# Staggered layout narrowed from the last channel pair to the last channel, with the prologue and the Vector, Scalar and Pool instruction order rearranged

A Trainium2 kernel in raw Bass, reviewed for correctness before it was run.

## The reference

~~~python
import numpy as np
import jax
import jax.numpy as jnp
def _softmax(x, axis=-1):
    return jax.nn.softmax(x, axis=axis)
def _gelu(x):
    return jax.nn.gelu(x, approximate=True)
def _silu(x):
    return jax.nn.silu(x)
def _sigmoid(x):
    return jax.nn.sigmoid(x)
def _layernorm(x, axis=-1, eps=1e-5):
    m = jnp.mean(x, axis=axis, keepdims=True)
    v = jnp.var(x, axis=axis, keepdims=True)
    return (x - m) / jnp.sqrt(v + eps)
def _scatter_add(tgt, idx, src, axis=0):
    return tgt.at[idx].add(src)
def _segment_sum(src, seg, n):
    return jax.ops.segment_sum(src, seg, n)
kernel_name = 'mk_conv_preact_d1_conv_nchw256_e9570a'
def setup_inputs(seed: int = 0):
    np.random.seed(seed)
    _w = jnp.asarray
    def _rec_inputs():
        import jax
        import jax.numpy as jnp
        _gk = jax.random.key(seed)
        x = -7.109e-05 + 0.9999 * jax.random.normal(jax.random.fold_in(_gk, 1), (16, 256, 128, 128), jnp.float32)
        return x
    x = _rec_inputs()
    def _L0_conv_setup():
        import jax, jax.numpy as jnp
        import numpy as np
        POS_IDX = np.array([0, 2, 4, 10, 14, 20, 22, 24])
        NEG_IDX = np.array([6, 7, 8, 11, 13, 16, 17, 18])
        def _build_rpdc_kernel(weight):
            C = weight.shape[0]
            w = weight.reshape(C, 1, 9)
            tap = w[:, :, 1:]
            buf = jnp.zeros((C, 1, 25), dtype=weight.dtype)
            buf = buf.at[:, :, POS_IDX].set(tap)
            buf = buf.at[:, :, NEG_IDX].set(-tap)
            return buf.reshape(C, 1, 5, 5)
        key = jax.random.key(seed)
        kx, kw = jax.random.split(key)
        x = jax.random.normal(kx, (16, 256, 128, 128), dtype=jnp.float32)
        weight = jax.random.normal(kw, (256, 1, 3, 3), dtype=jnp.float32) * 0.1
        return {'x': x, 'weight': weight}
    _L0_conv_all = _L0_conv_setup()
    _L0_conv_in = {k: v for k, v in _L0_conv_all.items() if k in ('weight', )}
    del _L0_conv_all
    return {
        "x": x,
        "L0_conv_weight": _L0_conv_in["weight"],
    }
def reference(x, L0_conv_weight):
    import jax
    import jax.numpy as jnp
    def _L0_conv_ref(x, weight):
        import jax, jax.numpy as jnp
        import numpy as np
        POS_IDX = np.array([0, 2, 4, 10, 14, 20, 22, 24])
        NEG_IDX = np.array([6, 7, 8, 11, 13, 16, 17, 18])
        def _build_rpdc_kernel(weight):
            C = weight.shape[0]
            w = weight.reshape(C, 1, 9)
            tap = w[:, :, 1:]
            buf = jnp.zeros((C, 1, 25), dtype=weight.dtype)
            buf = buf.at[:, :, POS_IDX].set(tap)
            buf = buf.at[:, :, NEG_IDX].set(-tap)
            return buf.reshape(C, 1, 5, 5)
        C = weight.shape[0]
        kernel = _build_rpdc_kernel(weight)
        return jax.lax.conv_general_dilated(x, kernel, window_strides=(1, 1), padding=[(2, 2), (2, 2)], rhs_dilation=(1, 1), dimension_numbers=('NCHW', 'OIHW', 'NCHW'), feature_group_count=C)
    def _gn(v, G=32, eps=1e-5):
        B_, C_, H_, W_ = v.shape
        g = v.reshape(B_, G, C_ // G, H_, W_)
        m = jnp.mean(g, axis=(2, 3, 4), keepdims=True)
        s = jnp.var(g, axis=(2, 3, 4), keepdims=True)
        return ((g - m) / jnp.sqrt(s + eps)).reshape(v.shape)
    def _ln_c(v, eps=1e-6):
        m = jnp.mean(v, axis=1, keepdims=True)
        s = jnp.var(v, axis=1, keepdims=True)
        return (v - m) / jnp.sqrt(s + eps)
    def _ln_t(v, eps=1e-5):
        m = jnp.mean(v, axis=-1, keepdims=True)
        s = jnp.var(v, axis=-1, keepdims=True)
        return (v - m) / jnp.sqrt(s + eps)
    def _to_tokens(v):
        B_, C_, H_, W_ = v.shape
        return v.reshape(B_, C_, H_ * W_).transpose(0, 2, 1)
    def _from_tokens(t, like):
        B_, C_, H_, W_ = like.shape
        return t.transpose(0, 2, 1).reshape(B_, C_, H_, W_)
    x = x + _L0_conv_ref(_gn(x), L0_conv_weight)
    return x
_drawn_inputs = setup_inputs
def setup_inputs(seed=0):
    import zlib
    import numpy as np
    out = dict(_drawn_inputs(seed))
    spreads = {}
    factors = {}
    for name, (base, spread) in spreads.items():
        noise = np.random.default_rng([zlib.crc32(name.encode()), seed]).standard_normal(out[name].shape)
        drawn = base * np.exp(spread * noise) if base else spread * noise
        out[name] = jnp.asarray(drawn.astype(out[name].dtype))
    for name, factor in factors.items():
        out[name] = (out[name] * factor).astype(out[name].dtype)
    return out
~~~

## The kernel before

This version passed the check below.

~~~python
from contextlib import ExitStack
import numpy as np
import concourse.bass as bass
from concourse import mybir
F32 = mybir.dt.float32
F32R = mybir.dt.float32r
ALU = mybir.AluOpType
ACT = mybir.ActivationFunctionType
P = 128
BLK = 32
QR = P // BLK
HALO = 2
OUTW = BLK - 2 * HALO
TAPS = 8
PERIOD = 5
DH = 5
DIAGS = DH + QR - 1
CG = 8
QB = 4
SLOTS = 4
PAIRS = CG // 2
RING = 4
AHEAD = 3
STAGGERED = PAIRS - 1
SLOT_BUFFER = [0, 1, 0, 2]
REUSE = [2, PAIRS, 2, PAIRS]
BANKS = 2
EPS = 1e-5
POS = [0, 2, 4, 10, 14, 20, 22, 24]
NEG = [6, 7, 8, 11, 13, 16, 17, 18]
SCALE_STEPS = ["inverse", "square", "ratio", "scale"]
def after(t, step):
    return t * len(SCALE_STEPS) + (SCALE_STEPS.index(step) + 1)
def preact_conv(nc, x, taps, tap_select, band_mask, out):
    B, C, H, W = x.shape
    G = C // CG
    assert H == P and B // QB == SLOTS
    NBLK = -(-W // OUTW)
    WP = NBLK * OUTW
    GAP = WP - W
    ROWS = QB * NBLK
    IS = BLK + 2
    HALF = ROWS // 2 * BLK
    REPS = -(-OUTW // PERIOD)
    NJ = DH * PERIOD
    N_ALL = CG * H * W
    x_q = x.rearrange("(k b) (g c) (i q) w -> g k b q i c w", b=QB, c=CG, q=QR)
    out_q = out.rearrange("(k b) (g c) (i q) w -> g k b q i c w", b=QB, c=CG, q=QR)
    with ExitStack() as ctx:
        def sb(name, shape, dt=F32):
            return ctx.enter_context(nc.sbuf_tensor(name, shape, dt))
        def sem(name):
            return ctx.enter_context(nc.semaphore(name))
        SLOT = CG * QB * WP + 2 * HALO
        xt = sb("xt", [P, SLOTS, SLOT])
        patches = sb("patches", [P, max(SLOT_BUFFER) + 1, 2 * ROWS, IS])
        hi = sb("hi", [P, RING, 2 * ROWS, IS], F32R)
        lo = sb("lo", [P, RING, 2 * ROWS, IS], F32R)
        z = sb("z", [P, 2, QB, CG // 2 * NBLK, BLK])
        bands = sb("bands", [P, CG, 2, 3 * QR, BLK], F32R)
        periods = sb("periods", [P, C, NJ])
        per_hi = sb("per_hi", [P, CG, DIAGS * PERIOD], F32R)
        per_lo = sb("per_lo", [P, CG, DIAGS * PERIOD], F32R)
        mask = sb("mask", [P, REPS * PERIOD])
        ones = sb("ones", [P, P])
        eps = sb("eps", [P, 1])
        sum_x = sb("sum_x", [P, 2, QB])
        sum_d2 = sb("sum_d2", [P, 2, QB])
        mean = sb("mean", [P, SLOTS, QB])
        var = sb("var", [P, QB])
        root = sb("root", [P, QB])
        inverse = sb("inverse", [P, QB])
        square = sb("square", [P, QB])
        ratio = sb("ratio", [P, QB])
        spare = sb("spare", [P, 1])
        scale = sb("scale", [P, SLOTS, QB])
        scratch = xt[0:TAPS, SLOTS - 2:SLOTS].rearrange("p k n -> p (k n)")
        select_t = scratch[:, 0:NJ * P].rearrange("t (j k) -> t j k", j=NJ)
        taps_t = scratch[:, NJ * P:NJ * P + C]
        conv = ctx.enter_context(nc.psum_tensor("conv", [P, BANKS, 2, 512], F32))
        mean_ps = ctx.enter_context(nc.psum_tensor("mean_ps", [P, 512], F32))
        var_ps = ctx.enter_context(nc.psum_tensor("var_ps", [P, 512], F32))
        unused = ctx.enter_context(nc.psum_tensor("unused", [P, CG, W], F32))
        loaded = [sem(f"loaded{k}") for k in range(SLOTS)]
        stored = sem("stored")
        consts_in = sem("consts_in")
        ones_set = sem("ones_set")
        zeros_set = sem("zeros_set")
        period_made = sem("period_made")
        period_kept = sem("period_kept")
        per_hi_made = sem("per_hi_made")
        per_lo_made = sem("per_lo_made")
        band_made = sem("band_made")
        sum_made = sem("sum_made")
        d2_made = sem("d2_made")
        mean_summed = sem("mean_summed")
        d2_summed = sem("d2_summed")
        mean_made = sem("mean_made")
        root_made = sem("root_made")
        scale_step = sem("scale_step")
        border_set = sem("border_set")
        patches_made = sem("patches_made")
        ends_set = sem("ends_set")
        hi_made = sem("hi_made")
        lo_made = sem("lo_made")
        conv_made = sem("conv_made")
        bank_free = sem("bank_free")
        added = sem("added")
        def x_cols(k, first, n):
            at = xt[:, k, HALO + first:HALO + first + 1]
            return bass.AP(tensor=at.tensor, offset=at.offset, ap=[at.ap[0], [CG * WP, QB], [WP, CG], [1, n]])
        def slot_image(k, b):
            return x_cols(k, 0, W)[:, b]
        def bands_of(c, part):
            e = 0 if c // 2 == STAGGERED else QR - HALO
            return bands[:, c, part, e:e + DIAGS, 0:REPS * PERIOD].rearrange("p e (a r) -> p e a r", r=PERIOD)
        def repeated(v):
            return v.rearrange("p (e r) -> p e r", r=PERIOD).unsqueeze(2).broadcast_to([P, DIAGS, REPS, PERIOD])
        def mask_of():
            return mask[:, :].rearrange("p (a r) -> p a r", r=PERIOD).unsqueeze(1)\
                .broadcast_to([P, DIAGS, REPS, PERIOD])
        def per_parts():
            for q in range(QR):
                for channels, e in ((slice(0, 2 * STAGGERED), q), (slice(2 * STAGGERED, CG), (q + HALO) % QR)):
                    yield slice(q * BLK, (q + 1) * BLK), channels, slice(e * PERIOD, e * PERIOD + NJ)
        PER_PARTS = 2 * QR
        periods_g = periods[:, :, :].rearrange("p (g c) j -> p g c j", c=CG)
        block = ctx.enter_context(nc.Block())
        @block.sync
        def _(sp):
            def load(g, k):
                for b in range(QB):
                    for q in range(QR):
                        sp.dma_start(slot_image(k, b)[q * BLK:(q + 1) * BLK], x_q[g, k, b, q])\
                            .then_inc(loaded[k], 16)
            def store(g, k):
                t = g * SLOTS + k
                for b in range(QB):
                    sp.wait_ge(added, (t * 2 + 1) * QB + b + 1)
                    for q in range(QR):
                        sp.dma_start(out_q[g, k, b, q], slot_image(k, b)[q * BLK:(q + 1) * BLK])\
                            .then_inc(stored, 16)
                sp.wait_ge(stored, (t * 16 + 16) * QB * QR)
            sp.dma_start(select_t, tap_select).then_inc(consts_in, 16)
            sp.dma_start(taps_t, taps).then_inc(consts_in, 16)
            sp.dma_start(mask[:, :], band_mask).then_inc(consts_in, 16)
            for k in range(SLOTS):
                if k == SLOTS - 2:
                    sp.wait_ge(period_made, NJ)
                load(0, k)
            with sp.Fori(0, G - 1) as g:
                for k in range(SLOTS):
                    store(g, k)
                    load(g + 1, k)
            for k in range(SLOTS):
                store(G - 1, k)
        @block.tensor
        def _(pe):
            pe.wait_ge(consts_in, 48)
            for j in range(NJ):
                if j >= 2 * BANKS:
                    pe.wait_ge(period_kept, j - 2 * BANKS + 1)
                nc.tensor.matmul(conv[:, j // 2 % BANKS, j % 2, 0:C], select_t[:, j, :], taps_t,
                                 start=True, stop=True).then_inc(period_made, 1)
            pe.wait_ge(ones_set, 2)
            def mean_sum(t, k):
                pe.wait_ge(sum_made, t * QB + QB)
                nc.tensor.matmul(mean_ps[:, 0:QB], ones[:, :], sum_x[:, k % 2, :], start=True, stop=True)\
                    .then_inc(mean_summed, 1)
            def d2_sum(t, k):
                pe.wait_ge(d2_made, t * QB + QB)
                nc.tensor.matmul(var_ps[:, 0:QB], ones[:, :], sum_d2[:, k % 2, :], start=True, stop=True)\
                    .then_inc(d2_summed, 1)
            def quads(g, first, last):
                for k in range(SLOTS):
                    t = g * SLOTS + k
                    for c in range(CG):
                        if k == 0:
                            pe.wait_ge(band_made, (g * CG + c + 1) * 2)
                        if c % 2 == 0:
                            pe.wait_ge(lo_made, t * PAIRS + c // 2 + 1)
                        pe.wait_ge(bank_free, t * CG + c + 1)
                        if c // 2 == STAGGERED:
                            windows = [(0, 1), (QR, 0)]
                        else:
                            windows = [(0, 2), (QR, 1), (2 * QR, 0)]
                        products = [(*window, *parts) for window in windows
                                    for parts in ((0, hi), (0, lo), (1, hi))]
                        for n, (e, place, part, moving) in enumerate(products):
                            pair = moving[:, (k * PAIRS + c // 2) % RING].rearrange("p (b n) i -> p b n i", b=QB)
                            for half in range(2):
                                mm = nc.tensor.matmul(
                                    conv[:, c % BANKS, half, 0:HALF],
                                    bands[:, c, part, e:e + QR, :],
                                    pair[:, half * (QB // 2):(half + 1) * (QB // 2),
                                         c % 2 * NBLK:(c % 2 + 1) * NBLK, place:place + BLK],
                                    start=(n == 0), stop=(n == len(products) - 1))
                        mm.then_inc(conv_made, 1)
                        if c == 0:
                            d2_sum(t, k)
                        if c == 0 and not (last and k + 1 >= SLOTS):
                            mean_sum(t + 1, k + 1)
            mean_sum(0, 0)
            quads(0, True, False)
            with pe.Fori(1, G - 1) as g:
                quads(g, False, False)
            quads(G - 1, False, True)
        @block.scalar
        def _(act):
            def sums(t, g, k, images):
                act.wait_ge(loaded[k % SLOTS], (g * 16 + 16) * QB * QR)
                for b in images:
                    if b > 0:
                        act.wait_ge(sum_made, t * QB + b)
                    elif not isinstance(t, int) or t > 0:
                        act.wait_ge(d2_made, t * QB)
                    nc.scalar.activation(unused[:, :, :], slot_image(k % SLOTS, b), ACT.Identity,
                                         accum_out=sum_x[:, k % 2, b:b + 1]).then_inc(sum_made, 1)
            def make_mean(t, k):
                act.wait_ge(mean_summed, t + 1)
                nc.scalar.activation(mean[:, k % SLOTS, :], mean_ps[:, 0:QB], ACT.Identity, scale=1.0 / N_ALL)\
                    .then_inc(mean_made, 1)
            def set_border(t, k):
                act.wait_ge(mean_made, t + 1)
                m = mean[:, k % SLOTS, :].unsqueeze(2).unsqueeze(3)
                nc.scalar.activation(x_cols(k % SLOTS, W, GAP), m.broadcast_to([P, QB, CG, GAP]), ACT.Identity)\
                    .then_inc(border_set, 1)
                act.wait_ge(border_set, t * 2 + 1)
                nc.scalar.activation(x_cols(k % SLOTS, -HALO, HALO)[:, :, 0:1], m.broadcast_to([P, QB, 1, HALO]),
                                     ACT.Identity).then_inc(border_set, 1)
            def squares(t, k, images):
                act.wait_ge(mean_made, t + 1)
                for b in images:
                    if b > 0:
                        act.wait_ge(d2_made, t * QB + b)
                    nc.scalar.activation(unused[:, :, :], slot_image(k % SLOTS, b), ACT.Square,
                                         bias=mean[:, k % SLOTS, b:b + 1], scale=-1.0,
                                         accum_out=sum_d2[:, k % 2, b:b + 1]).then_inc(d2_made, 1)
            def take_root(t, first):
                act.wait_ge(d2_summed, t + 1)
                if not first:
                    act.wait_ge(scale_step, after(t - 1, "scale"))
                nc.scalar.activation(var[:, :], var_ps[:, 0:QB], ACT.Identity, bias=eps[:, :], scale=1.0 / N_ALL)\
                    .then_inc(root_made, 1)
                nc.scalar.activation(root[:, :], var_ps[:, 0:QB], ACT.Sqrt, bias=eps[:, :], scale=1.0 / N_ALL)\
                    .then_inc(root_made, 1)
            def ends(n, p, k, quad):
                if not isinstance(n, int) or n >= REUSE[p]:
                    act.wait_ge(lo_made, n - REUSE[p] + 1)
                act.wait_ge(mean_made, quad + 1)
                m = mean[:, k % SLOTS, :].unsqueeze(2).unsqueeze(3).broadcast_to([P, QB, 2 * NBLK, 2])
                v = patches[:, SLOT_BUFFER[p]].rearrange("p (b n) i -> p b n i", b=QB)
                if p != STAGGERED:
                    nc.scalar.activation(v[:, :, :, 0:IS:IS - 1], m, ACT.Identity).then_inc(ends_set, 1)
                else:
                    for part, place in ((slice(0, HALO * BLK), BLK), (slice(HALO * BLK, P), 0)):
                        nc.scalar.activation(v[part, :, :, place:place + 1], m[part, :, :, 0:1], ACT.Identity)\
                            .then_inc(ends_set, 1)
            def split_hi(n, slot, quad):
                p = slot % PAIRS
                if p in (0, 1, STAGGERED):
                    ends(n, p, slot // PAIRS, quad)
                    act.wait_ge(ends_set, quad * 4 + p + 1)
                act.wait_ge(patches_made, n + 1)
                if not isinstance(n, int) or n >= RING:
                    act.wait_ge(bank_free, (n - RING) * 2 + 2 + BANKS)
                used = BLK + 1 if p == STAGGERED else IS
                nc.scalar.activation(hi[:, slot % RING, :, 0:used], patches[:, SLOT_BUFFER[p], :, 0:used],
                                     ACT.Identity).then_inc(hi_made, 1)
            def round_periods(g):
                if not isinstance(g, int) or g >= 1:
                    act.wait_ge(band_made, g * CG * 2)
                    act.wait_ge(per_lo_made, g * PER_PARTS)
                for part, channels, at in per_parts():
                    nc.scalar.activation(per_hi[part, channels, at], periods_g[part, g, channels],
                                         ACT.Identity).then_inc(per_hi_made, 1)
            def quads(g, first, last):
                nc.scalar.activation(spare[:, :], ones[:, 0:1], ACT.Sqrt)
                for k in range(SLOTS):
                    t = g * SLOTS + k
                    ahead = not (last and k + 1 >= SLOTS)
                    for p in range(PAIRS):
                        if not (last and k * PAIRS + p + AHEAD >= SLOTS * PAIRS):
                            split_hi(t * PAIRS + p + AHEAD, k * PAIRS + p + AHEAD, t + (p + AHEAD) // PAIRS)
                        half = range(p % 2 * (QB // 2), (p % 2 + 1) * (QB // 2))
                        if p == 0:
                            take_root(t, first and k == 0)
                        if p == 0 and ahead:
                            make_mean(t + 1, k + 1)
                            set_border(t + 1, k + 1)
                        if p < 2 and ahead:
                            squares(t + 1, k + 1, half)
                        if p >= 2 and not (last and k + 2 >= SLOTS):
                            sums(t + 2, g + (k + 2) // SLOTS, k + 2, half)
                    if k == SLOTS - 2 and not last:
                        round_periods(g + 1)
            act.wait_ge(zeros_set, SLOTS + 3)
            act.wait_ge(period_kept, NJ)
            round_periods(0)
            sums(0, 0, 0, range(QB))
            make_mean(0, 0)
            set_border(0, 0)
            squares(0, 0, range(QB))
            for n in range(AHEAD):
                split_hi(n, n, 0)
            sums(1, 0, 1, range(QB))
            quads(0, True, False)
            with act.Fori(1, G - 1) as g:
                quads(g, False, False)
            quads(G - 1, False, True)
        @block.gpsimd
        def _(pool):
            for k in range(SLOTS - 2):
                nc.gpsimd.memset(xt[:, k, CG * QB * WP:], 0.0).then_inc(zeros_set, 1)
            nc.gpsimd.memset(per_hi[:, :, :].bitcast(F32), 0.0).then_inc(zeros_set, 1)
            nc.gpsimd.memset(per_lo[:, :, :].bitcast(F32), 0.0).then_inc(zeros_set, 1)
            def rest_of_periods(g):
                if not isinstance(g, int) or g >= 1:
                    pool.wait_ge(band_made, g * CG * 2)
                    pool.wait_ge(lo_made, (g * SLOTS - 1) * PAIRS + AHEAD)
                for n, (part, channels, at) in enumerate(per_parts()):
                    if n > 0:
                        pool.wait_ge(per_lo_made, g * PER_PARTS + n)
                    pool.wait_ge(per_hi_made, g * PER_PARTS + n + 1)
                    nc.gpsimd.tensor_tensor(per_lo[part, channels, at], periods_g[part, g, channels],
                                            per_hi[part, channels, at].bitcast(F32), ALU.subtract)\
                        .then_inc(per_lo_made, 1)
            def make_bands(g, p):
                pool.wait_ge(per_lo_made, (g + 1) * PER_PARTS)
                for c in (2 * p, 2 * p + 1):
                    for part, per in enumerate((per_hi, per_lo)):
                        nc.gpsimd.tensor_tensor(bands_of(c, part), mask_of(), repeated(per[:, c, :].bitcast(F32)),
                                                ALU.mult).then_inc(band_made, 1)
            def rest(n, slot):
                p = slot % PAIRS
                pool.wait_ge(hi_made, n + 1)
                used = BLK + 1 if p == STAGGERED else IS
                nc.gpsimd.tensor_tensor(lo[:, slot % RING, :, 0:used], patches[:, SLOT_BUFFER[p], :, 0:used],
                                        hi[:, slot % RING, :, 0:used].bitcast(F32), ALU.subtract)\
                    .then_inc(lo_made, 1)
            def quads(g, first, last):
                for k in range(SLOTS):
                    t = g * SLOTS + k
                    if k == SLOTS - 1 and not last:
                        rest_of_periods(g + 1)
                        pool.wait_ge(per_lo_made, (g + 2) * PER_PARTS)
                    for p in range(PAIRS):
                        n, slot = t * PAIRS + p + AHEAD, k * PAIRS + p + AHEAD
                        if not (last and slot >= SLOTS * PAIRS):
                            rest(n, slot)
                        if k == SLOTS - 1 and not last and p >= 2:
                            pool.wait_ge(conv_made, t * CG + 2 * (p - 1))
                            make_bands(g + 1, p - 2)
                        if k == 0 and p < 2 and not first:
                            pool.wait_ge(conv_made, t * CG)
                            make_bands(g, p + 2)
            pool.wait_ge(consts_in, 48)
            pool.wait_ge(period_made, NJ)
            for k in range(SLOTS - 2, SLOTS):
                nc.gpsimd.memset(xt[:, k, CG * QB * WP:], 0.0).then_inc(zeros_set, 1)
            pool.wait_ge(zeros_set, SLOTS + 3)
            rest_of_periods(0)
            for p in range(PAIRS):
                make_bands(0, p)
            for n in range(AHEAD):
                rest(n, n)
            quads(0, True, False)
            with pool.Fori(1, G - 1) as g:
                quads(g, False, False)
            quads(G - 1, False, True)
        @block.vector
        def _(dve):
            SECOND_ADDS = {1: [0], 2: [1], 3: [2, 3]}
            FIRST_ADDS = {5: [0, 1, 2], 7: [3]}
            def scale_of(t, k, step):
                if step == "inverse":
                    dve.wait_ge(root_made, t * 2 + 2)
                    nc.vector.reciprocal(inverse[:, :], root[:, :]).then_inc(scale_step, 1)
                if step == "square":
                    dve.wait_ge(scale_step, after(t, "inverse"))
                    nc.vector.scalar_tensor_tensor(out=square[:, :], in0=inverse[:, :], scalar=-0.5, in1=inverse[:, :],
                                                   op0=ALU.mult, op1=ALU.mult).then_inc(scale_step, 1)
                if step == "ratio":
                    dve.wait_ge(scale_step, after(t, "square"))
                    nc.vector.tensor_tensor(ratio[:, :], square[:, :], var[:, :], ALU.mult).then_inc(scale_step, 1)
                if step == "scale":
                    dve.wait_ge(scale_step, after(t, "ratio"))
                    nc.vector.scalar_tensor_tensor(out=scale[:, k % SLOTS, :], in0=ratio[:, :], scalar=1.5,
                                                   in1=inverse[:, :], op0=ALU.add, op1=ALU.mult)\
                        .then_inc(scale_step, 1)
            def to_patches(n, slot, quad):
                k, c = slot // PAIRS % SLOTS, slot % PAIRS * 2
                p = slot % PAIRS
                if not isinstance(n, int) or n >= REUSE[p]:
                    dve.wait_ge(lo_made, n - REUSE[p] + 1)
                dve.wait_ge(border_set, quad * 2 + 2)
                first = xt[:, k, c * WP:c * WP + 1]
                src = bass.AP(tensor=first.tensor, offset=first.offset,
                              ap=[first.ap[0], [CG * WP, QB], [OUTW, 2 * NBLK], [1, BLK]])
                v = patches[:, SLOT_BUFFER[p]]
                if p != STAGGERED:
                    nc.vector.transpose(v[:, :, 1:1 + BLK], src).then_inc(patches_made, 1)
                else:
                    nc.vector.transpose(v[0:HALO * BLK, :, 0:BLK], src[0:HALO * BLK])
                    nc.vector.transpose(v[HALO * BLK:P, :, 1:1 + BLK], src[HALO * BLK:P]).then_inc(patches_made, 1)
            def from_patches(t, k, c, first):
                dve.wait_ge(conv_made, t * CG + c + 1)
                if c == 0:
                    if not (first and k == 0):
                        dve.wait_ge(added, (t * 2 - 1) * QB)
                if c == CG // 2:
                    if not (first and k == 0):
                        dve.wait_ge(added, t * 2 * QB)
                at = c % (CG // 2) * NBLK
                dst = z[:, c // (CG // 2), :, at:at + NBLK, :]
                nc.vector.transpose(dst, conv[:, c % BANKS, :, 0:HALF]).then_inc(bank_free, 1)
            def add(t, k, half, b):
                if half == 0 and b == 0:
                    dve.wait_ge(scale_step, after(t, "scale"))
                dve.wait_ge(bank_free, t * CG + (half + 1) * (CG // 2) + BANKS)
                at = (b * CG + half * (CG // 2)) * WP + HALO
                result = xt[:, k, at:at + CG // 2 * WP].rearrange("p (n w) -> p n w", w=OUTW)
                nc.vector.scalar_tensor_tensor(out=result, in0=z[:, half, b, :, 0:OUTW], scalar=scale[:, k, b:b + 1],
                                               in1=result, op0=ALU.mult, op1=ALU.add).then_inc(added, 1)
            def quads(g, first, last):
                for k in range(SLOTS):
                    t = g * SLOTS + k
                    for c in range(CG):
                        if c % 2 == 0 and not (last and k * PAIRS + c // 2 + AHEAD >= SLOTS * PAIRS):
                            to_patches(t * PAIRS + c // 2 + AHEAD, k * PAIRS + c // 2 + AHEAD,
                                       t + (c // 2 + AHEAD) // PAIRS)
                        from_patches(t, k, c, first)
                        if c == 3:
                            scale_of(t, k, "square")
                        for b in SECOND_ADDS.get(c, ()) if not (first and k == 0) else ():
                            add(t - 1, (k - 1) % SLOTS, 1, b)
                        for b in FIRST_ADDS.get(c, ()):
                            add(t, k, 0, b)
                        if c == 2:
                            scale_of(t, k, "inverse")
                        if c == 3:
                            scale_of(t, k, "ratio")
                        if c == 4:
                            scale_of(t, k, "scale")
                if last:
                    for b in range(QB):
                        add(t, k, 1, b)
            nc.vector.memset(bands[:, :, :, :, :].bitcast(F32), 0.0).then_inc(zeros_set, 1)
            nc.vector.memset(ones[:, :], 1.0).then_inc(ones_set, 1)
            nc.vector.memset(eps[:, :], EPS).then_inc(ones_set, 1)
            dve.wait_ge(consts_in, 48)
            for j in range(NJ):
                dve.wait_ge(period_made, j + 1)
                nc.vector.tensor_copy(periods[:, :, j], conv[:, j // 2 % BANKS, j % 2, 0:C]).then_inc(period_kept, 1)
            for n in range(AHEAD):
                to_patches(n, n, 0)
            dve.sem_inc(bank_free, BANKS)
            quads(0, True, False)
            with dve.Fori(1, G - 1) as g:
                quads(g, False, False)
            quads(G - 1, False, True)
def tap_selection():
    s = np.zeros((TAPS, DH, PERIOD, QR, BLK), np.float32)
    for d in range(DH):
        for r in range(PERIOD):
            for wi in range(BLK):
                at = 5 * (DH - 1 - d) + (wi - r) % PERIOD
                if at in POS:
                    s[POS.index(at), d, r, :, wi] = 1.0
                if at in NEG:
                    s[NEG.index(at), d, r, :, wi] = -1.0
    return s.reshape(TAPS, DH * PERIOD, P)
def band_positions():
    m = np.zeros((QR, BLK, -(-OUTW // PERIOD) * PERIOD), np.float32)
    for wi in range(BLK):
        m[:, wi, max(0, wi - 2 * HALO):min(OUTW, wi + 1)] = 1.0
    return m.reshape(P, -1)
def kernel(x, L0_conv_weight):
    import numpy as _np
    import concourse.bacc as _bacc
    from concourse import mybir as _mybir
    from concourse.bass_utils import run_bass_kernel_spmd as _run
    nc = _bacc.Bacc("TRN2", target_bir_lowering=False, num_devices=1)
    arrays = {
        "x_dram": _np.ascontiguousarray(x),
        "taps_dram": _np.ascontiguousarray(_np.asarray(L0_conv_weight).reshape(-1, TAPS + 1)[:, 1:].T),
        "tap_select_dram": tap_selection(),
        "band_mask_dram": band_positions(),
    }
    args = [nc.dram_tensor(n, a.shape, _mybir.dt.from_np(a.dtype), kind="ExternalInput").ap()
            for n, a in arrays.items()]
    out = nc.dram_tensor("out_dram", arrays["x_dram"].shape, _mybir.dt.float32, kind="ExternalOutput").ap()
    preact_conv(nc, *args, out)
    r = _run(nc, [arrays], core_ids=[0])
    return r.results[0]["out_dram"]
~~~

## The change

Only channel 7 of each group of eight now uses the staggered two-window patch layout; channel 6 returns to the ordinary three-window form, so pair 3 holds one channel of each kind and its whole 34-column patch is filled and split. The prologue starts the first image sums as soon as slot 0 has landed, moves the zeroing of `bands` to Pool, and interleaves band building with the first remainders so that the first convolution can start earlier. In the steady state the Vector engine empties a PSUM bank before making the next patches, except at channels 2 and 4. The Scalar engine divides its look-ahead sums three and one instead of two and two.

~~~diff
--- before.py
+++ after.py
@@ -20,9 +20,9 @@
 SLOTS = 4
 PAIRS = CG // 2
 RING = 4
 AHEAD = 3
-STAGGERED = PAIRS - 1
+STAGGERED = CG - 1
 SLOT_BUFFER = [0, 1, 0, 2]
 REUSE = [2, PAIRS, 2, PAIRS]
 BANKS = 2
 EPS = 1e-5
@@ -111,18 +111,18 @@
             return bass.AP(tensor=at.tensor, offset=at.offset, ap=[at.ap[0], [CG * WP, QB], [WP, CG], [1, n]])
         def slot_image(k, b):
             return x_cols(k, 0, W)[:, b]
         def bands_of(c, part):
-            e = 0 if c // 2 == STAGGERED else QR - HALO
+            e = 0 if c == STAGGERED else QR - HALO
             return bands[:, c, part, e:e + DIAGS, 0:REPS * PERIOD].rearrange("p e (a r) -> p e a r", r=PERIOD)
         def repeated(v):
             return v.rearrange("p (e r) -> p e r", r=PERIOD).unsqueeze(2).broadcast_to([P, DIAGS, REPS, PERIOD])
         def mask_of():
             return mask[:, :].rearrange("p (a r) -> p a r", r=PERIOD).unsqueeze(1)\
                 .broadcast_to([P, DIAGS, REPS, PERIOD])
         def per_parts():
             for q in range(QR):
-                for channels, e in ((slice(0, 2 * STAGGERED), q), (slice(2 * STAGGERED, CG), (q + HALO) % QR)):
+                for channels, e in ((slice(0, STAGGERED), q), (slice(STAGGERED, CG), (q + HALO) % QR)):
                     yield slice(q * BLK, (q + 1) * BLK), channels, slice(e * PERIOD, e * PERIOD + NJ)
         PER_PARTS = 2 * QR
         periods_g = periods[:, :, :].rearrange("p (g c) j -> p g c j", c=CG)
         block = ctx.enter_context(nc.Block())
@@ -179,9 +179,9 @@
                             pe.wait_ge(band_made, (g * CG + c + 1) * 2)
                         if c % 2 == 0:
                             pe.wait_ge(lo_made, t * PAIRS + c // 2 + 1)
                         pe.wait_ge(bank_free, t * CG + c + 1)
-                        if c // 2 == STAGGERED:
+                        if c == STAGGERED:
                             windows = [(0, 1), (QR, 0)]
                         else:
                             windows = [(0, 2), (QR, 1), (2 * QR, 0)]
                         products = [(*window, *parts) for window in windows
@@ -247,27 +247,30 @@
             def ends(n, p, k, quad):
                 if not isinstance(n, int) or n >= REUSE[p]:
                     act.wait_ge(lo_made, n - REUSE[p] + 1)
                 act.wait_ge(mean_made, quad + 1)
-                m = mean[:, k % SLOTS, :].unsqueeze(2).unsqueeze(3).broadcast_to([P, QB, 2 * NBLK, 2])
+                m = mean[:, k % SLOTS, :].unsqueeze(2).unsqueeze(3)
                 v = patches[:, SLOT_BUFFER[p]].rearrange("p (b n) i -> p b n i", b=QB)
-                if p != STAGGERED:
-                    nc.scalar.activation(v[:, :, :, 0:IS:IS - 1], m, ACT.Identity).then_inc(ends_set, 1)
-                else:
-                    for part, place in ((slice(0, HALO * BLK), BLK), (slice(HALO * BLK, P), 0)):
-                        nc.scalar.activation(v[part, :, :, place:place + 1], m[part, :, :, 0:1], ACT.Identity)\
-                            .then_inc(ends_set, 1)
+                if p != STAGGERED // 2:
+                    nc.scalar.activation(v[:, :, :, 0:IS:IS - 1], m.broadcast_to([P, QB, 2 * NBLK, 2]),
+                                         ACT.Identity).then_inc(ends_set, 1)
+                    return
+                nc.scalar.activation(v[:, :, 0:NBLK, 0:IS:IS - 1], m.broadcast_to([P, QB, NBLK, 2]), ACT.Identity)\
+                    .then_inc(ends_set, 1)
+                for part, places in ((slice(0, HALO * BLK), slice(BLK, IS)), (slice(HALO * BLK, P), slice(0, IS, IS - 1))):
+                    nc.scalar.activation(v[part, :, NBLK:, places],
+                                         m.broadcast_to([P, QB, NBLK, 2])[part],
+                                         ACT.Identity).then_inc(ends_set, 1)
             def split_hi(n, slot, quad):
                 p = slot % PAIRS
-                if p in (0, 1, STAGGERED):
+                if p != 2:
                     ends(n, p, slot // PAIRS, quad)
-                    act.wait_ge(ends_set, quad * 4 + p + 1)
+                    act.wait_ge(ends_set, quad * 5 + (5 if p == 3 else p + 1))
                 act.wait_ge(patches_made, n + 1)
                 if not isinstance(n, int) or n >= RING:
                     act.wait_ge(bank_free, (n - RING) * 2 + 2 + BANKS)
-                used = BLK + 1 if p == STAGGERED else IS
-                nc.scalar.activation(hi[:, slot % RING, :, 0:used], patches[:, SLOT_BUFFER[p], :, 0:used],
-                                     ACT.Identity).then_inc(hi_made, 1)
+                nc.scalar.activation(hi[:, slot % RING], patches[:, SLOT_BUFFER[p]], ACT.Identity)\
+                    .then_inc(hi_made, 1)
             def round_periods(g):
                 if not isinstance(g, int) or g >= 1:
                     act.wait_ge(band_made, g * CG * 2)
                     act.wait_ge(per_lo_made, g * PER_PARTS)
@@ -290,27 +293,30 @@
                             set_border(t + 1, k + 1)
                         if p < 2 and ahead:
                             squares(t + 1, k + 1, half)
                         if p >= 2 and not (last and k + 2 >= SLOTS):
-                            sums(t + 2, g + (k + 2) // SLOTS, k + 2, half)
+                            sums(t + 2, g + (k + 2) // SLOTS, k + 2, range(QB - 1) if p == 2 else range(QB - 1, QB))
                     if k == SLOTS - 2 and not last:
                         round_periods(g + 1)
+            sums(0, 0, 0, range(QB))
             act.wait_ge(zeros_set, SLOTS + 3)
             act.wait_ge(period_kept, NJ)
             round_periods(0)
-            sums(0, 0, 0, range(QB))
+            act.wait_ge(ones_set, 2)
             make_mean(0, 0)
             set_border(0, 0)
+            split_hi(0, 0, 0)
             squares(0, 0, range(QB))
-            for n in range(AHEAD):
+            for n in range(1, AHEAD):
                 split_hi(n, n, 0)
             sums(1, 0, 1, range(QB))
             quads(0, True, False)
             with act.Fori(1, G - 1) as g:
                 quads(g, False, False)
             quads(G - 1, False, True)
         @block.gpsimd
         def _(pool):
+            nc.gpsimd.memset(bands[:, :, :, :, :].bitcast(F32), 0.0).then_inc(zeros_set, 1)
             for k in range(SLOTS - 2):
                 nc.gpsimd.memset(xt[:, k, CG * QB * WP:], 0.0).then_inc(zeros_set, 1)
             nc.gpsimd.memset(per_hi[:, :, :].bitcast(F32), 0.0).then_inc(zeros_set, 1)
             nc.gpsimd.memset(per_lo[:, :, :].bitcast(F32), 0.0).then_inc(zeros_set, 1)
@@ -333,12 +339,10 @@
                                                 ALU.mult).then_inc(band_made, 1)
             def rest(n, slot):
                 p = slot % PAIRS
                 pool.wait_ge(hi_made, n + 1)
-                used = BLK + 1 if p == STAGGERED else IS
-                nc.gpsimd.tensor_tensor(lo[:, slot % RING, :, 0:used], patches[:, SLOT_BUFFER[p], :, 0:used],
-                                        hi[:, slot % RING, :, 0:used].bitcast(F32), ALU.subtract)\
-                    .then_inc(lo_made, 1)
+                nc.gpsimd.tensor_tensor(lo[:, slot % RING], patches[:, SLOT_BUFFER[p]],
+                                        hi[:, slot % RING].bitcast(F32), ALU.subtract).then_inc(lo_made, 1)
             def quads(g, first, last):
                 for k in range(SLOTS):
                     t = g * SLOTS + k
                     if k == SLOTS - 1 and not last:
@@ -359,18 +363,22 @@
             for k in range(SLOTS - 2, SLOTS):
                 nc.gpsimd.memset(xt[:, k, CG * QB * WP:], 0.0).then_inc(zeros_set, 1)
             pool.wait_ge(zeros_set, SLOTS + 3)
             rest_of_periods(0)
-            for p in range(PAIRS):
-                make_bands(0, p)
-            for n in range(AHEAD):
-                rest(n, n)
+            make_bands(0, 0)
+            rest(0, 0)
+            make_bands(0, 1)
+            rest(1, 1)
+            make_bands(0, 2)
+            rest(2, 2)
+            make_bands(0, 3)
             quads(0, True, False)
             with pool.Fori(1, G - 1) as g:
                 quads(g, False, False)
             quads(G - 1, False, True)
         @block.vector
         def _(dve):
+            BEFORE_FROM = (2, 4)
             SECOND_ADDS = {1: [0], 2: [1], 3: [2, 3]}
             FIRST_ADDS = {5: [0, 1, 2], 7: [3]}
             def scale_of(t, k, step):
                 if step == "inverse":
@@ -393,17 +401,21 @@
                 p = slot % PAIRS
                 if not isinstance(n, int) or n >= REUSE[p]:
                     dve.wait_ge(lo_made, n - REUSE[p] + 1)
                 dve.wait_ge(border_set, quad * 2 + 2)
-                first = xt[:, k, c * WP:c * WP + 1]
-                src = bass.AP(tensor=first.tensor, offset=first.offset,
-                              ap=[first.ap[0], [CG * WP, QB], [OUTW, 2 * NBLK], [1, BLK]])
-                v = patches[:, SLOT_BUFFER[p]]
-                if p != STAGGERED:
-                    nc.vector.transpose(v[:, :, 1:1 + BLK], src).then_inc(patches_made, 1)
+                v = patches[:, SLOT_BUFFER[p]].rearrange("p (b n) i -> p b n i", b=QB)
+                def channels(c, count):
+                    first = xt[:, k, c * WP:c * WP + 1]
+                    return bass.AP(tensor=first.tensor, offset=first.offset,
+                                   ap=[first.ap[0], [CG * WP, QB], [OUTW, count * NBLK], [1, BLK]])
+                if p != STAGGERED // 2:
+                    nc.vector.transpose(v[:, :, :, 1:1 + BLK], channels(c, 2)).then_inc(patches_made, 1)
                 else:
-                    nc.vector.transpose(v[0:HALO * BLK, :, 0:BLK], src[0:HALO * BLK])
-                    nc.vector.transpose(v[HALO * BLK:P, :, 1:1 + BLK], src[HALO * BLK:P]).then_inc(patches_made, 1)
+                    nc.vector.transpose(v[:, :, 0:NBLK, 1:1 + BLK], channels(c, 1))
+                    rows01, rows23 = slice(0, HALO * BLK), slice(HALO * BLK, P)
+                    nc.vector.transpose(v[rows01, :, NBLK:, 0:BLK], channels(c + 1, 1)[rows01])
+                    nc.vector.transpose(v[rows23, :, NBLK:, 1:1 + BLK], channels(c + 1, 1)[rows23])\
+                        .then_inc(patches_made, 1)
             def from_patches(t, k, c, first):
                 dve.wait_ge(conv_made, t * CG + c + 1)
                 if c == 0:
                     if not (first and k == 0):
@@ -425,12 +437,15 @@
             def quads(g, first, last):
                 for k in range(SLOTS):
                     t = g * SLOTS + k
                     for c in range(CG):
+                        if c not in BEFORE_FROM:
+                            from_patches(t, k, c, first)
                         if c % 2 == 0 and not (last and k * PAIRS + c // 2 + AHEAD >= SLOTS * PAIRS):
                             to_patches(t * PAIRS + c // 2 + AHEAD, k * PAIRS + c // 2 + AHEAD,
                                        t + (c // 2 + AHEAD) // PAIRS)
-                        from_patches(t, k, c, first)
+                        if c in BEFORE_FROM:
+                            from_patches(t, k, c, first)
                         if c == 3:
                             scale_of(t, k, "square")
                         for b in SECOND_ADDS.get(c, ()) if not (first and k == 0) else ():
                             add(t - 1, (k - 1) % SLOTS, 1, b)
@@ -444,9 +459,8 @@
                             scale_of(t, k, "scale")
                 if last:
                     for b in range(QB):
                         add(t, k, 1, b)
-            nc.vector.memset(bands[:, :, :, :, :].bitcast(F32), 0.0).then_inc(zeros_set, 1)
             nc.vector.memset(ones[:, :], 1.0).then_inc(ones_set, 1)
             nc.vector.memset(eps[:, :], EPS).then_inc(ones_set, 1)
             dve.wait_ge(consts_in, 48)
             for j in range(NJ):
~~~

## The check

The check is the build for the chip, then a run in the instruction-level simulator with its race detector on. The run must end, and the outputs must be finite and agree with the reference within bounds. The ways it can end:

A. it passes
B. a data race: two accesses to the same memory (SBUF, PSUM or DRAM) that nothing orders, a PSUM bank conflict among them
C. a semaphore race: a wait that different increments can meet, or an increment or clear that is not ordered with a wait and can change what the wait sees
D. deadlock or hang: instructions wait on each other for ever, whether the build finds the cycle, the simulator stops, or the run times out
E. NaN or inf turns up in an output or on the way
F. wrong values: finite, but they differ from the reference by more than the check allows
G. a read of memory that was never written or still holds another tile's data, or an access out of bounds
H. the build refuses the kernel: no space, an operand or instruction that the hardware rules do not allow, or a check of the builder such as low-precision accumulation
I. the chip stops the program with an error

## The review, before the run

**Pair 3 patches (buffer 2).** This is the largest change.
- Channel 6: `v[:, :, 0:NBLK, 1:1 + BLK]` fills columns 1..32, and `ends` fills 0 and 33.
- Channel 7, partitions 0..63: data fills 0..31 and `slice(BLK, IS)` fills 32 and 33.
- Channel 7, partitions 64..127: data fills 1..32 and `slice(0, IS, IS - 1)` fills 0 and 33.

All 34 columns are written and the ACT and DVE writes are disjoint, so the full-width `hi`/`lo` split reads nothing unwritten. Only the last of the three transposes increments `patches_made`. The earlier version relied on the same in-order completion for its two. Reuse waits for `lo_made >= n-3`, the remainder of pair n-4, the buffer's last reader.

**ends_set.** Pairs 0 and 1 add one each and pair 3 adds three, so five per quad. Pair 0 waits 5q+1, pair 1 waits 5q+2 and pair 3 waits 5q+5. Program order is pair 0, 1, 3, so each wait names exactly its own increments. Pair 2 still inherits pair 0's ends in buffer 0.

**Band layout.** `per_parts`, `bands_of` and the windows all switch on channel 7.
- Channel 6: base 2, offset q, indices 2..9, windows (0,2), (4,1), (8,0), the same as channels 0..5. It reads columns up to 33, which `hi` and `lo` now hold.
- Channel 7, q=0: offset 2, so window (0,1) gives d = 6-qo, which is right for the row block below.
- Channel 7, q=2: offset 0, so the same window gives d = 4-qo, which is right for the same row block.

**zeros_set.** Pool makes all seven increments: bands, two tails, `per_hi`, `per_lo`, two tails. ACT and Pool both wait for 7. The Trainium skill's GPSIMD Engine Reference says that consecutive Pool instructions do not order the Q7 cores. Here `pool.wait_ge(zeros_set, SLOTS + 3)` stands between the memset of `bands` and `make_bands`.

**Early sums.** `sums(0, 0, 0, range(QB))` now precedes the zeros wait. It reads slot 0 up to column 4470, while the memset starts at 4480. `set_border`, which does reach 4481, still follows the wait. `unused` and `sum_x` keep their `sum_made`, `mean_made` and `d2_made` waits.

**Prologue cycle.** `split_hi(0)` needs `to_patches(0)`, which needs `border_set >= 2`, just made by ACT. `to_patches(2)` needs `lo_made >= 1`. Pool reaches `rest(0,0)` after `make_bands(0,0)`, which needs only the period splits. `rest(1)` and `rest(2)` need `split_hi(1)` and `split_hi(2)`, which wait for no later Pool work. `band_made` still grows in channel order.

**DVE reorder.** This deserves the least trust.
- c=0: `from_patches` now comes before `to_patches(4t+3)`. PE's channel 0 needs `lo_made >= 4t+1`, its band and `bank_free >= 8t+1`, none of which depends on pair 4t+3.
- c=2: `to_patches(4t+4)` needs `lo_made >= 4t+3`, from the previous quad, and `border_set` of quad t+1. ACT makes that after `split_hi(4t+3)`, whose patches DVE made at c=0. PE's channel 0 supplies `d2_summed` and `mean_summed`.
- c=6: conv 6 needs `lo_made >= 4t+4`, from pair 4t+3 made at c=0. In a group's first slot its band follows `rest(4t+4)`, fed at c=2. The later `to_patches(4t+6)` needs only `lo_made >= 4t+5`.

No cycle appears, in slots 0 and 3 either. Pair 3's source is still read at c=0, before the quad's adds at c=5 and c=7 on the same engine.

**Other counts.** Ranges 0..2 and 3 give four `sum_made` per quad. The b=0 wait on `d2_made` is met by `squares(t+1)` at p<2. In the last quad the skip tests agree on all engines.

**Shapes.** The last source element, 3360+980+112+32 = 4484, ends exactly at `SLOT`. Transposes with three free dimensions were already built as sources. The new `act.wait_ge(ones_set, 2)` matches two DVE memsets. PSUM bank guards through `bank_free` are unchanged.

**Numerics.** Channel 6 uses the same three products per window as channels 0..5.

Chances: A 90%, B 3%, C 1%, D 2%, E 0.5%, F 1.5%, G 0.5%, H 1.3%, I 0.2%.
Forecast: A

## The result

The version passed the check.

## An earlier try

An earlier version of this change read memory that it had not written, or went out of bounds:

~~~text
RuntimeError: Attempt to read data for sbuf tensor patches (id: 7) accessed memory that's partially uninitialized
~~~

From that version to this one:

~~~diff
--- before.py
+++ after.py
@@ -256,9 +256,9 @@
                     return
                 nc.scalar.activation(v[:, :, 0:NBLK, 0:IS:IS - 1], m.broadcast_to([P, QB, NBLK, 2]), ACT.Identity)\
                     .then_inc(ends_set, 1)
-                for part, places in ((slice(0, HALO * BLK), slice(BLK, IS)), (slice(HALO * BLK, P), slice(0, 1))):
+                for part, places in ((slice(0, HALO * BLK), slice(BLK, IS)), (slice(HALO * BLK, P), slice(0, IS, IS - 1))):
                     nc.scalar.activation(v[part, :, NBLK:, places],
-                                         m.broadcast_to([P, QB, NBLK, places.stop - places.start])[part],
+                                         m.broadcast_to([P, QB, NBLK, 2])[part],
                                          ACT.Identity).then_inc(ends_set, 1)
             def split_hi(n, slot, quad):
                 p = slot % PAIRS
~~~

## Which parts matter

Each of these was run through the same check:

- the change without its part at lines 124 to 263 (from `for channels, e in ((slice(0, 2 * STAGGERED), q), (slice(2 * STAGGERED`) of the kernel before: was refused by the build ("IndexError: slice (Some(0), Some(14), None) for dimension 1 is out of range [0, 8] for [128, 8, 40] /   line 503, in kernel: preact_conv(nc, *args, out) /   line 208, in preact_conv: @block.scalar")
- the change without its part at lines 313 to 340 (from `for k in range(SLOTS - 2):`) of the kernel before: deadlocked ("DeadlockException: Deadlock detected! / simulate(): machine quiescent with 7 timeline(s) still parked — deadlock: /   core 0 I-1023: parked on SemWait { wait: SyncWait { sync_type: semaphore, id: 112, ant_name: Some("band_made"), wait_mode: sem_ge_imm, wait_value: Some(2), wait_reg: None }, receive_overhead_ns: 12 }")

## Why

**Coverage of buffer 2 decides.** The earlier try stopped with "Attempt to read data for sbuf tensor patches (id: 7) accessed memory that's partially uninitialized". Only the end-column statement differs between it and the passing version.

In channel 7, partitions 64..127, the transposes fill columns 1..32. The earlier `slice(0, 1)` added column 0 only, so column 33 had no writer. `SLOT_BUFFER = [0, 1, 0, 2]` gives buffer 2 to pair 3 alone, so no other pair could have filled it.

The first reader in code order is ACT's split, `nc.scalar.activation(hi[:, slot % RING], patches[:, SLOT_BUFFER[p]], ACT.Identity)`, which now takes all 34 columns. The version before the change split only `0:used`, 33 columns, for that pair. Now `slice(0, IS, IS - 1)` writes columns 0 and 33, and partitions 0..63 take 32 and 33 from `slice(BLK, IS)`.

Column 33 of channel 7 never reaches a product: its windows `[(0, 1), (QR, 0)]` read columns 0..32. The gap was a read of unwritten memory, with no effect on the convolution sums by the code.

**The constant and its uses move together.** `STAGGERED` went from a pair number, 3, to a channel number, 7. The run without lines 124 to 263 kept `2 * STAGGERED`, which is 14, and the build refused the slice on a dimension of 8. That run stopped at build, so it says nothing of the values. By the code, `per_parts`, `bands_of` and the windows all branch on channel 7. Had one still treated channel 6 as staggered, its band indices and windows would disagree and the values would be wrong (not run).

**Counts of `zeros_set`.** Pool now makes all seven increments: `bands`, two tails, `per_hi`, `per_lo`, two tails. The run without lines 313 to 340 lost the `bands` memset, while DVE's was already gone, so the count ends at six.

In code order, Pool's `pool.wait_ge(zeros_set, SLOTS + 3)` stands before `rest_of_periods(0)` and `make_bands(0, 0)`, the first code that raises `band_made`. PE waits for `band_made` at channel 0 of its first quad. Pool, the holder, is thus stuck on a count nobody can complete, and PE waits for Pool. The tool prints PE's side, `band_made` with `wait_value: Some(2)`, which is (0·8 + 0 + 1)·2.

That PE got so far fits the new place of `sums(0, 0, 0, range(QB))`: `mean_sum(0, 0)` comes earlier on PE and needs those four sums, and ACT now makes them before its own `zeros_set` wait.

**`ends_set`.** A quad now gives five increments: one each for pairs 0 and 1, three for pair 3. The wait `quad * 5 + (5 if p == 3 else p + 1)` matches. The old `quad * 4 + p + 1` would ask for 4 where pair 3 ends at 5, and fall further behind each quad, so the split could run with its last end write unwaited (not run).

**Reuse of buffer 2.** ACT's ends and DVE's transposes both wait for `lo_made` to reach n−3, the remainder of pair n−4, its last reader.

**DVE order.** Emptying channel 0's bank before making pair 4t+3 adds no cycle because PE's channel 0 needs `lo_made >= 4t+1`, its band and `bank_free >= 8t+1`, none of which depends on pair 4t+3. At channels 2 and 4 `to_patches` still comes first. The passing run ended, so the order as written has no deadlock at this shape. No run changes that order alone.

**Not settled.** No run isolates the sums divided three and one, the interleaved prologue, the added `ones_set` wait, or the reason channels 2 and 4 keep the old order.

## On a chip

`patches_made` rises only on the last of pair 3's three transposes; by the held-instruction model on the Trainium skill's page "VectorE: DVE Perf Modes", that one starts in another quadrant and so waits for all earlier Vector work, but the page calls this a model, and no run here was on a chip. How close the float32r products come on silicon rests on nothing shown.

## The review in hindsight

The forecast was right. The step that decided it is the column count per channel and partition half, closed with "All 34 columns are written and the ACT and DVE writes are disjoint, so the full-width `hi`/`lo` split reads nothing unwritten." The earlier try failed at exactly that place, with column 33 of partitions 64..127 missing, and the same count would have exposed it.

The count "Pool makes all seven increments" is the other one the runs bear out: with the `bands` memset left out, six increments met a wait for seven and the program deadlocked.

The review gave the DVE reorder the least trust. Its argument there holds by the code, but the runs shown do not test it separately. Among those runs the exposed places were buffer coverage, the memset moved between engines and the uses of the constant that changed its unit. G got 0.5%, after a column count that had closed that place for this version.

## What to carry to other kernels

When a change widens a read to a whole buffer, list the written columns for each partition range and each sub-block, and check that their union covers the read, including columns no later product uses; for a read like the `hi`/`lo` split here, the simulator refuses an unwritten byte either way. When an initialising write moves to another engine, count the increments of its semaphore again against every wait: one missing increment can stop engines far from it, and the printed waiter may be a victim. When a constant changes its unit, here from pair to channel, search for every use, arithmetic on it included.
